# A change to a kernel

A Trainium2 kernel in raw Bass. Each change is traced through the code before it is run; then its result is given, and at the end why.

## The inputs

From the reference program:

~~~python
kernel_name = 'mk_metaformer_d2_conv_nhwc256_r4_02ba76'
~~~

The reference program's inputs, by name, type and shape:

~~~text
x: float32 [16, 16, 8, 64]
L0_conv_in_w: float32 [64, 192]
L0_conv_in_b: float32 [192]
L0_conv_out_w: float32 [64, 64]
L0_conv_out_b: float32 [64]
L0_conv_gamma: float32 [64]
L0_conv_beta: float32 [64]
L0_ffn_gate_w: float32 [64, 16]
L0_ffn_gate_b: float32 [16]
L0_ffn_w1: float32 [16, 64, 128]
L0_ffn_w2: float32 [16, 64, 128]
L0_ffn_w3: float32 [16, 128, 64]
L1_conv_in_w: float32 [64, 192]
L1_conv_in_b: float32 [192]
L1_conv_out_w: float32 [64, 64]
L1_conv_out_b: float32 [64]
L1_conv_gamma: float32 [64]
L1_conv_beta: float32 [64]
L1_ffn_Wg: float32 [64, 8]
L1_ffn_bg: float32 [8]
L1_ffn_W1: float32 [8, 64, 256]
L1_ffn_b1: float32 [8, 256]
L1_ffn_W2: float32 [8, 256, 64]
L1_ffn_b2: float32 [8, 64]
~~~

## The kernel

This version passes the check below. Parts that the changes do not touch are left out, as marked.

~~~python
import concourse.bass as bass
from concourse import mybir
from contextlib import ExitStack
H, W, B, D = 16, 16, 8, 64
P = 128
GB = 2
GROUPS = B // GB
LAYERS = 2
UNITS = LAYERS * GROUPS
TOK = GB * H * W
HALF = H * W // P
TILES = GB * HALF
SEQ = 16
NSEQ = TOK // SEQ
PAD = SEQ + 1
SCAN = NSEQ * PAD + 1
EXPERTS = (16, 8)
STEPS = EXPERTS
PAIRS = tuple(e // 2 for e in EXPERTS)
HID = 128
EPS_C = 1e-6
# ... lines 22 to 28 stand in the diff
def by_scalar(n, u):
    first, last = NORM_BY_SCALAR[n]
    return first <= u <= last
def by_scalar_up_to(n, u):
    return sum(by_scalar(n, v) for v in range(u + 1))
def steps_before(u):
    return sum(STEPS[layer(v)] for v in range(u))
def pairs_before(u):
    return steps_before(u) // 2
def adds_before(u):
    return pairs_before(u) - u
# ... lines 40 to 50 stand in the diff
A_PERIOD = 5
SECOND_FROM = 1
A_FROM = (-2, -2, -2, -2, -5, -2, -2, 1)
FIRST_GATES = 2
# ... lines 55 to 61 stand in the diff
    return next(c for c, (layer_, first, end) in enumerate(UP_CHUNKS) if layer_ == l and first <= e < end)
def schedule():
    slots = [(-1, j) for j in range(BEFORE)] + [(u, j) for u in range(UNITS) for j in range(SLOTS)]
    plan, me_before, me_last = {}, {}, None
    done = {p: [0] * UNITS for p in "ABEX"}
    at = {p: [-99] * UNITS for p in "ABEX"}
# ... lines 68 to 71 left out
    for n, (u, j) in enumerate(slots):
# ... lines 73 to 80 left out
        def may(p, v, after):
# ... lines 82 to 85 left out
            return n - at[p][v] >= (GAPS[layer(u)][p][done[p][v]] if u >= 0 else FIRST_GAP if v else 1)
# ... lines 87 to 90 left out
        elif e < UNITS and e <= u + 1:
            due = len(GAPS[0]["E"]) if e == u and j == 2 else ME_FROM + 1 if e == u + 1 and last_slot(u, j) else 0
            while may("E", e, [("B", e)]) or done["E"][e] < due:
# ... lines 94 to 98 left out
        b = current("B")
        if b < UNITS and may("B", b, [("A", b)]):
            go("B", b)
        for v in range(UNITS):
# ... lines 103 to 107 left out
            if may("A", v, [("X", v - GROUPS)] if v >= GROUPS else []):
# ... lines 109 to 113 left out
    assert current("A") == current("B") == current("E") == UNITS and current("X") == UNITS - 1
# ... lines 115 to 120 left out
def metaformer(nc, x, L0_conv_in_w, L0_conv_in_b, L0_conv_out_w, L0_conv_out_b, L0_conv_gamma, L0_conv_beta,
# ... lines 122 to 132 left out
    x_rows = x.rearrange("(f h) w b d -> (h w) f (b d)", f=HALF)
    out_rows = out.rearrange("(f h) w b d -> (h w) f (b d)", f=HALF)
    before, beside, me_before = schedule()
    ctx = ExitStack()
    with ctx:
        def sb(name, shape, dt=fp32):
            return ctx.enter_context(nc.sbuf_tensor(name, shape, dt))
        def sem(name):
            return ctx.enter_context(nc.semaphore(name))
        ident = sb("ident", [P, P])
        iota_i = sb("iota_i", [P, 16], i32)
        iota = sb("iota", [P, 16])
        over_d = sb("over_d", [P, D])
        minus_half = sb("minus_half", [P, TILES])
        rows = sb("rows", [P, HALF, GROUPS, GB, D])
        in_raw = sb("in_raw", [P, LAYERS, 3 * D])
        in_wide = sb("in_wide", [P, 3, P])
# ... lines 150 to 156 stand in the diff
        columns = sb("columns", [P, 5, LAYERS])
        half_bias = sb("half_bias", [P, 3, LAYERS])
        expert_rows = sb("expert_rows", [20, P])
        expert_bias = sb("expert_bias", [P, 20])
        gate_bias = sb("gate_bias", [P, LAYERS, 16])
        up_raw = sb("up_raw", [P, 16, 2, HID])
        up_hi0 = sb("up_hi0", [P, 16, 2, HID], fp32r)
        up_lo0 = sb("up_lo0", [P, 16, 2, HID], fp32r)
        up_hi1 = sb("up_hi1", [P, 8, 2, HID], fp32r)
        up_lo1 = sb("up_lo1", [P, 8, 2, HID], fp32r)
        down0 = sb("down0", [P, 16, D])
        down1 = sb("down1", [P, 8, 2, D])
        stats = {n: sb(f"stats_{n}", [P, TILES, 6]) for n in "abe"}
# ... lines 170 to 177 stand in the diff
        tanh_i = sb("tanh_i", [P, TOK])
        tanh_o = sb("tanh_o", [P, TOK])
        value_i = sb("value_i", [P, TOK])
        lam_w = sb("lam_w", [P, SCAN])
        lam_h = sb("lam_h", [P, SCAN])
        add_w = sb("add_w", [P, SCAN])
# ... lines 184 to 190 stand in the diff
        best_at = sb("best_at", [P, TILES, 8], u32)
        best_atf = sb("best_atf", [P, TILES, 2])
        margin = sb("margin", [P, TILES])
        tanh_m = sb("tanh_m", [P, TILES])
        shares = sb("shares", [P, TILES, 2])
        pick = sb("pick", [P, 2, TILES, 16])
        gates = sb("gates", [P, TILES, 16])
        gates_t = sb("gates_t", [16, TOK])
        gates_b = sb("gates_b", [P, 2, 8, TOK])
        silu_h = sb("silu_h", [P, 2, TOK])
        hidden = sb("hidden", [P, 4, 2, TOK])
        weighted = sb("weighted", [P, 2, TOK])
        total = sb("total", [P, 2, TOK])
        gates_dram = nc.dram_tensor("gates_dram", (UNITS, 16, TOK), fp32, kind="Internal").ap()
# ... lines 205 to 216 stand in the diff
            return t[:, 0:NSEQ * PAD].rearrange("p (s n) -> p s n", n=PAD)[:, :, 1:PAD]
        def by_image(ap):
            return ap.rearrange("p (i s) n -> p i s n", i=GB)
        def turned(ap):
            return ap.rearrange("p (i s) n -> p i n s", i=GB)
        def square(t):
            return t.rearrange("p (i s n) -> p i s n", i=GB, s=H)
        s_x = [sem("rows_loaded_first"), sem("rows_loaded_others")]
        s_small = [sem(f"conv_weights_loaded{l}") for l in range(LAYERS)]
        s_up = [sem(f"up_loaded{c}") for c in range(len(UP_CHUNKS))]
        s_down = [sem(f"down_loaded{l}") for l in range(LAYERS)]
        s_in = [sem(f"in_weights_loaded{l}") for l in range(LAYERS)]
# ... lines 229 to 235 stand in the diff
        s_wide = sem("vectors_widened")
        s_bias_products = sem("bias_products")
        s_biases = sem("biases_ready")
        s_conv_w = sem("in_weights_split")
        s_out_w = sem("out_weights_ready")
        s_hi = sem("up_high_parts")
        s_split = sem("up_pairs_split")
        s_vturn = sem("vectors_turned")
        s_columns = sem("columns_ready")
        s_dve = sem("vector_chain")
# ... lines 246 to 256 stand in the diff
        s_tanh_o = sem("tanh_o_ready")
        s_lam = sem("lambdas_ready")
        s_add_w = sem("row_inputs_ready")
        s_add_h = sem("column_inputs_ready")
        s_scan_w = sem("row_scans_done")
        s_scan_h = sem("column_scans_done")
        s_sum_w = sem("row_scans_summed")
        s_sum_h = sem("column_scans_summed")
# ... lines 265 to 271 stand in the diff
        s_pick = sem("best_marked")
        s_tm = sem("margin_tanh")
        s_gates = sem("gates_ready")
        s_gateturn = sem("gates_turned")
        s_gatec = sem("gates_copied")
        s_gsent = [sem(f"gates_sent{k}") for k in range(2)]
# ... lines 278 to 291 left out
        N0 = steps_before(GROUPS)
# ... lines 293 to 297 left out
        def each_slot(u):
            per = SLOTS // STEPS[layer(u)]
            for i in range(STEPS[layer(u)]):
                yield i, [s for j in range(per) for s in beside[u][per * i + j]]
        def group_rows(u):
            return rows[:, :, u % GROUPS, :, :].rearrange("p f i d -> p i f d")
        def by_tile(t):
            return t.rearrange("p (i f) d -> p i f d", i=GB)
# ... lines 306 to 309 left out
        def _(sp):
            def load_rows(first, end, s):
                sp.dma_start(rows[:, :, first:end, :, :].rearrange("p f g i d -> p f (g i d)"),
                             x_rows[:, :, first * GB * D:end * GB * D]).then_inc(s, 16)
            def load_up(c):
                l, first, end = UP_CHUNKS[c]
                e = slice(first, end)
                for k in range(2):
                    part = slice(k * D, (k + 1) * D)
                    if l == 0:
                        for n, w in enumerate((L0_ffn_w1, L0_ffn_w2)):
                            sp.dma_start(up_raw[part, e, n, :], w[e, :, :].rearrange("e d h -> d e h")).then_inc(s_up[c], 16)
                    else:
                        sp.dma_start(up_raw[part, e, :, :],
# ... lines 324 to 329 left out
            def load_conv(l):
                sp.dma_start(out_raw[:, l, :], conv_out_w[l]).then_inc(s_small[l], 16)
# ... lines 332 to 336 left out
            for l in range(LAYERS):
                load_vector(l, 0, conv_in_b[l], s_in_b)
            for l in range(LAYERS):
                for i, src in enumerate((gamma[l], beta[l], conv_out_b[l], gate_b[l])):
                    load_vector(l, (3 + i) * D, src, s_vectors)
            load_rows(1, GROUPS, s_x[1])
# ... lines 343 to 354 left out
            def broadcast_gates(u):
                sp.wait_ge(s_gatec, u + 1)
                e = EXPERTS[layer(u)]
# ... lines 358 to 363 left out
                for first, end, s in loads:
                    for k in range(2):
                        sp.dma_start(gates_b[k * D:(k + 1) * D, u % 2, first:end, :],
                                     by_pair[k:k + 1, first:end, :].broadcast_to([D, end - first, TOK])).then_inc(s, 16)
            def store_rows(u):
                g = u % GROUPS
                sp.wait_ge(s_exit, u + 1)
                sp.dma_start(out_rows[:, :, g * GB * D:(g + 1) * GB * D],
                             rows[:, :, g, :, :].rearrange("p f i d -> p f (i d)")).then_inc(s_out, 16)
            for u in range(UNITS):
# ... lines 374 to 376 left out
                if u >= GROUPS + 2:
# ... lines 378 to 380 left out
            sp.wait_ge(s_out, 16 * GROUPS)
        @block.gpsimd
        def _(pool):
            chain = [0]
            def link(ins):
                chain[0] += 1
                ins.then_inc(s_pool, 1)
                pool.wait_ge(s_pool, chain[0])
            nc.gpsimd.memset(vectors[:, :], 0.0).then_inc(s_zeroed, 1)
            link(nc.gpsimd.memset(ident[:, :], 0.0))
            nc.gpsimd.affine_select(out=ident[:, :], in_=ident[:, :], compare_op=ALU.not_equal, fill=1.0, base=0,
                                    pattern=[[-1, P]], channel_multiplier=1).then_inc(s_const, 1)
            link(nc.gpsimd.iota(iota_i[:, :], [[1, 16]], base=0, channel_multiplier=0))
            pool.wait_ge(s_const, 1)
            by_channel = ident[:, :].rearrange("p (h d e) -> p h d e", d=2, e=2)
            nc.gpsimd.tensor_tensor(over_d[:, :].rearrange("p (h e) -> p h e", e=2), by_channel[:, :, 0, :],
                                    by_channel[:, :, 1, :], ALU.add).then_inc(s_const, 1)
            nc.gpsimd.tensor_copy(iota[:, :], iota_i[:, :]).then_inc(s_const, 1)
            link(nc.gpsimd.memset(minus_half[:, :], -0.5))
            for t in (lam_w, lam_h, add_w, add_h):
                last = nc.gpsimd.memset(t[:, 0:SCAN:PAD], 0.0)
# ... lines 402 to 412 stand in the diff
                last.then_inc(s_rstd[n], 1)
            def split_up(pair):
                hi, lo = (up_hi0, up_lo0) if pair < 8 else (up_hi1, up_lo1)
                e = slice(2 * pair % 16, 2 * pair % 16 + 2)
                pool.wait_ge(s_hi, pair + 1)
                wait_up(pool, pair)
                nc.gpsimd.tensor_tensor(lo[:, e, :, :], up_raw[:, e, :, :], hi[:, e, :, :].bitcast(fp32),
                                        ALU.subtract).then_inc(s_split, 1)
            def scans(u, k):
                if k == 0:
                    make_rstd("a", u, EPS_C)
                elif k == 8:
# ... lines 425 to 427 left out
                    nc.gpsimd.tensor_tensor(square(gated[:, :]), by_image(body(fwd_w)), by_image(body(rev_w)),
                                            ALU.add).then_inc(s_sum_w, 1)
                elif k == 9 and u >= SUMS_BY_VECTOR:
                    pool.wait_ge(s_scan_h, u + 1)
                    link(nc.gpsimd.tensor_tensor(body(fwd_h), body(fwd_h), body(rev_h), ALU.add))
# ... lines 433 to 441 stand in the diff
                    make_rstd("e", u, EPS_T)
                elif k == 7:
                    pool.wait_ge(s_tm, u + 1)
                    nc.gpsimd.tensor_scalar(shares[:, :, 0], tanh_m[:, :], 0.5, 0.5, ALU.mult, ALU.add)
                    link(nc.gpsimd.tensor_scalar(shares[:, :, 1], tanh_m[:, :], -0.5, 0.5, ALU.mult, ALU.add))
                    pool.wait_ge(s_pick, u + 1)
                    p, share = pick[:, :, :, 0:e], shares[:, :, :].rearrange("p t k -> p k t").unsqueeze(3)
                    link(nc.gpsimd.tensor_tensor(p, p, share.broadcast_to([P, 2, TILES, e]), ALU.mult))
                    if u:
                        pool.wait_ge(s_gateturn, u)
                    nc.gpsimd.tensor_tensor(gates[:, :, 0:e], pick[:, 0, :, 0:e], pick[:, 1, :, 0:e],
                                            ALU.add).then_inc(s_gates, 1)
            def add_pair(u, i):
# ... lines 455 to 461 left out
                nc.gpsimd.tensor_tensor(t, t, weighted[:, q % 2, :], ALU.add).then_inc(s_sum, 1)
            def stages(slot):
                for part, u, k in slot:
                    if part == "A":
                        scans(u, k)
                    elif part == "B":
                        conv(u, k)
                    elif part == "E":
# ... lines 470 to 474 left out
            for u in range(UNITS):
                for i, slot in each_slot(u):
                    if i % 2 == 0:
                        if i >= 4:
                            add_pair(u, i // 2 - 2)
                        elif u:
                            add_pair(u - 1, PAIRS[layer(u - 1)] + i // 2 - 2)
# ... lines 482 to 490 left out
        def _(act):
            def round_up(pair):
# ... lines 493 to 495 left out
                nc.scalar.activation(hi[:, e, :, :], up_raw[:, e, :, :], ACT.Copy).then_inc(s_hi, 1)
            def normalise(n, u, tile):
                if not by_scalar(n, u):
                    return
                act.wait_ge(s_rstd[n], u + 1)
                if u:
                    act.wait_ge(s_turn[n], u)
                for t in range(TILES):
# ... lines 504 to 511 stand in the diff
            def scans(u, k):
                l = layer(u)
                if k == 1:
                    normalise("a", u, group_rows(u))
                elif k == 3:
                    act.wait_ge(s_turn["a"], u + 1)
                    if u:
                        act.wait_ge(s_proj, 3 * u)
                    nc.scalar.activation(conv_z[:, :], MA[:, :], ACT.Copy).then_inc(s_z["a"], 1)
                elif k == 4:
# ... lines 522 to 525 left out
                    else:
                        act.wait_ge(s_columns, 1)
                    nc.scalar.activation(tanh_f[:, :], MA[:, :], ACT.Tanh, bias=half_bias[:, F_B, l:l + 1],
                                         scale=0.5).then_inc(s_tanh_f, 1)
                elif k == 5:
# ... lines 531 to 533 left out
                    nc.scalar.activation(tanh_i[:, :], MA[:, :], ACT.Tanh, bias=half_bias[:, I_B, l:l + 1], scale=0.5)
                    nc.scalar.activation(value_i[:, :], MA[:, :], ACT.Identity,
                                         bias=column(l, I_B)).then_inc(s_value, 1)
                elif k == 6:
# ... lines 538 to 543 left out
                    nc.scalar.activation(by_image(body(lam_w)), square(tanh_f[:, :]), ACT.Copy, bias=0.5,
                                         scale=0.5).then_inc(s_lam, 1)
                    act.wait_ge(s_proj, 3 * u + 3)
                    nc.scalar.activation(tanh_o[:, :], MA[:, :], ACT.Tanh, bias=half_bias[:, O_B, l:l + 1],
                                         scale=0.5).then_inc(s_tanh_o, 1)
                elif k == 7:
                    act.wait_ge(s_add_w, u + 1)
                    if u:
                        act.wait_ge(s_scan_h, u)
# ... lines 553 to 567 stand in the diff
                if k == 1:
                    normalise("e", u, group_rows(u))
                elif k == 3:
                    act.wait_ge(s_turn["e"], u + 1)
                    if u >= 2:
                        act.wait_ge(s_upb, steps_before(u - 1))
                    nc.scalar.activation(tok_z[:, u % 2, :], ME[:, :], ACT.Copy).then_inc(s_z["e"], 1)
# ... lines 575 to 579 left out
                elif k == 8:
# ... lines 581 to 583 left out
                    nc.scalar.activation(gates_t[0:e, :], ME[0:e, :], ACT.Copy).then_inc(s_gatec, 1)
            def step(u, i):
# ... lines 586 to 588 left out
                if layer(u) == 0:
# ... lines 590 to 592 left out
                else:
                    if n == N0:
                        act.wait_ge(s_biases, 1)
                    act.wait_ge(s_dn, (n - 4) // 2 + 1)
                    nc.scalar.activation(hidden[:, n % 4, 0, :], UP[:, a, :], ACT.Gelu,
                                         bias=expert_bias[:, 2 * i:2 * i + 1]).then_inc(s_hid1a, 1)
                    act.wait_ge(s_upb, n + 1)
                    nc.scalar.activation(hidden[:, n % 4, 1, :], UP[:, a + 1, :], ACT.Gelu,
                                         bias=expert_bias[:, 2 * i + 1:2 * i + 2]).then_inc(s_hid1, 1)
            def stages(slot):
# ... lines 603 to 610 stand in the diff
                stages(slot)
                for pair in pairs_split_at(j):
                    round_up(pair)
            for u in range(UNITS):
                for i, slot in each_slot(u):
                    step(u, i)
# ... lines 617 to 623 left out
        def _(dve):
            chain = [0]
            def link(ins):
                chain[0] += 1
                ins.then_inc(s_dve, 1)
                dve.wait_ge(s_dve, chain[0])
            def turned_vectors(first, end):
                return DOWN[:, first * LAYERS:end * LAYERS].rearrange("p (w l) -> p w l", l=LAYERS)
            def widen_in_biases():
                dve.wait_ge(s_in_b, 16 * LAYERS)
# ... lines 634 to 640 left out
            def in_biases():
                dve.wait_ge(s_vturn, 1)
                nc.vector.tensor_copy(columns[:, 0:3, :], turned_vectors(0, 3))
                nc.vector.tensor_scalar(half_bias[:, :, :], turned_vectors(0, 3), 0.5, None,
                                        ALU.mult).then_inc(s_columns, 1)
            def widen_vectors():
                dve.wait_ge(s_vectors, 16 * 4 * LAYERS)
                both = wide[:, GAMMA:BETA + 1, :].rearrange("p w (k d) -> p w k d", k=2)
# ... lines 649 to 652 left out
            def vectors_ready():
                dve.wait_ge(s_vturn, 2)
                nc.vector.tensor_copy(columns[:, 3:5, :], turned_vectors(3, 5)).then_inc(s_columns, 1)
            def in_weights(l):
# ... lines 657 to 660 left out
                    nc.vector.tensor_copy(fog[:, OUTPUT, e:P:2], in_raw[:, l, D:2 * D])
                    d = e
                    last = nc.vector.tensor_copy(
                        fog[:, INPUT, :].rearrange("p (h d e) -> p h d e", d=2, e=2)[:, :, d, :],
                        in_raw[:, l, 0:D].rearrange("p (h e) -> p h e", e=2))
                link(last)
# ... lines 667 to 681 stand in the diff
            def make_moments(n, u, tile):
# ... lines 683 to 708 stand in the diff
                else:
                    dve.wait_ge(s_rstd[n], u + 1)
                    dve.wait_ge(s_norm[n], u + 1)
                    link(nc.vector.tensor_tensor(norm[n][:, :, :], norm[n][:, :, :],
                                                 rstd[n][:, :].unsqueeze(2).broadcast_to([P, TILES, D]), ALU.mult))
                    link(nc.vector.tensor_copy(high.bitcast(fp32r), norm[n][:, :, :]))
                nc.vector.tensor_tensor(low, norm[n][:, :, :], high, ALU.subtract).then_inc(s_parts[n], 1)
            def scans(u, k):
                if k == 0:
                    if u < GROUPS:
                        dve.wait_ge(s_x[min(u, 1)], 16)
                    else:
                        dve.wait_ge(s_exit, u - GROUPS + 1)
                    make_moments("a", u, group_rows(u))
                elif k == 2:
                    make_parts("a", u)
                elif k == 6:
                    dve.wait_ge(s_value, u + 1)
                    link(nc.vector.scalar_tensor_tensor(value_i[:, :], tanh_i[:, :], 1.0, value_i[:, :],
                                                        ALU.add, ALU.mult))
# ... lines 729 to 734 left out
                    nc.vector.scalar_tensor_tensor(by_image(body(add_w)), square(tanh_f[:, :]), 1.0,
                                                   square(value_i[:, :]), ALU.subtract, ALU.mult).then_inc(s_add_w, 1)
                elif k == 7:
# ... lines 738 to 741 left out
                    nc.vector.tensor_tensor_scan(fwd_w[:, 0:SCAN - 1], lam_w[:, 0:SCAN - 1], add_w[:, 0:SCAN - 1],
                                                 0.0, ALU.mult, ALU.add)
                    nc.vector.tensor_tensor_scan(rev_w[:, SCAN - 1:0:-1], lam_w[:, SCAN - 1:0:-1],
                                                 add_w[:, SCAN - 1:0:-1], 0.0, ALU.mult, ALU.add).then_inc(s_scan_w, 1)
                elif k == 8:
# ... lines 747 to 750 left out
                    nc.vector.tensor_tensor_scan(fwd_h[:, 0:SCAN - 1], lam_h[:, 0:SCAN - 1], add_h[:, 0:SCAN - 1],
                                                 0.0, ALU.mult, ALU.add)
                    nc.vector.tensor_tensor_scan(rev_h[:, SCAN - 1:0:-1], lam_h[:, SCAN - 1:0:-1],
                                                 add_h[:, SCAN - 1:0:-1], 0.0, ALU.mult, ALU.add).then_inc(s_scan_h, 1)
                elif k == 9 and u < SUMS_BY_VECTOR:
                    dve.wait_ge(s_scan_h, u + 1)
                    link(nc.vector.tensor_tensor(body(fwd_h), body(fwd_h), body(rev_h), ALU.add))
                    dve.wait_ge(s_sum_w, u + 1)
                    nc.vector.tensor_tensor(square(gated[:, :]), square(gated[:, :]), turned(body(fwd_h)),
                                            ALU.add).then_inc(s_sum_h, 1)
                elif k == 10:
                    dve.wait_ge(s_sum_h, u + 1)
                    dve.wait_ge(s_tanh_o, u + 1)
                    nc.vector.scalar_tensor_tensor(gated[:, :], tanh_o[:, :], 1.0, gated[:, :],
                                                   ALU.add, ALU.mult).then_inc(s_gated, 1)
            def conv(u, k):
# ... lines 767 to 779 stand in the diff
                if k == 0:
                    dve.wait_ge(s_conv, u + 1)
                    make_moments("e", u, group_rows(u))
                elif k == 2:
                    make_parts("e", u)
                elif k == 5:
                    dve.wait_ge(s_lg, u + 1)
                    if u == 0:
                        dve.wait_ge(s_biases, 1)
                    link(nc.vector.tensor_tensor(
                        logits[:, :, 0:e], ME[:, 0:TILES * e].rearrange("p (t e) -> p t e", t=TILES),
                        gate_bias[:, l, 0:e].unsqueeze(1).broadcast_to([P, TILES, e]), ALU.add))
                    for t in range(TILES):
                        last = nc.vector.max(best[:, t, :], logits[:, t, 0:e])
                    link(last)
                    nc.vector.tensor_tensor(margin[:, :], best[:, :, 0], best[:, :, 1], ALU.subtract).then_inc(s_margin, 1)
                    for t in range(TILES):
                        last = nc.vector.max_index(best_at[:, t, :], best[:, t, :], logits[:, t, 0:e])
                    link(last)
                    link(nc.vector.tensor_copy(best_atf[:, :, :], best_at[:, :, 0:2]))
                    if u:
                        dve.wait_ge(s_gates, u)
                    else:
                        dve.wait_ge(s_const, 3)
                    places = iota[:, 0:e].unsqueeze(1).unsqueeze(1).broadcast_to([P, 2, TILES, e])
                    at = best_atf[:, :, :].rearrange("p t k -> p k t").unsqueeze(3).broadcast_to([P, 2, TILES, e])
                    nc.vector.tensor_tensor(pick[:, :, :, 0:e], places, at, ALU.is_equal).then_inc(s_pick, 1)
            def leave(u, k):
                if k == 1:
                    dve.wait_ge(s_xturn, u + 1)
                    dve.wait_ge(s_conv, u + 1)
                    r = group_rows(u)
                    m = tiles(ME[:, :])
                    link(nc.vector.tensor_tensor(r, r, by_tile(m[:, :, 0:D]), ALU.add))
                    nc.vector.tensor_tensor(r, r, by_tile(m[:, :, D:P]), ALU.add).then_inc(s_exit, 1)
            def step(u, i):
                if layer(u):
# ... lines 817 to 822 left out
                nc.vector.tensor_tensor(hidden[:, n % 4, 0, :], silu_h[:, n % 2, :], UP[:, 2 * (n % 2) + 1, :],
                                        ALU.mult).then_inc(s_hid0, 1)
            def weigh_pair(u, i):
# ... lines 826 to 842 left out
                if layer(u) == 0:
                    nc.vector.tensor_tensor(dst, DOWN[:, :], g, ALU.mult).then_inc(s_pm, 1)
                else:
                    nc.vector.scalar_tensor_tensor(dst, DOWN[:, :], expert_bias[:, 16 + i:17 + i], g,
                                                   ALU.add, ALU.mult).then_inc(s_pm, 1)
            def stages(slot):
                for part, u, k in slot:
                    if part == "A":
                        scans(u, k)
                    elif part == "B":
                        conv(u, k)
                    elif part == "E":
# ... lines 855 to 861 stand in the diff
                        weigh_pair(u, i // 2 - 2)
                    elif u:
                        weigh_pair(u - 1, PAIRS[layer(u - 1)] + i // 2 - 2)
            for j, slot in enumerate(before):
                stages(slot)
                if j == 1:
                    in_weights(0)
                elif j == 2:
                    widen_in_biases()
                elif j == 3:
                    in_biases()
                elif j == 4:
# ... lines 874 to 888 stand in the diff
            for i in (-2, -1):
                weigh_pair(UNITS - 1, PAIRS[1] + i)
            leave(UNITS - 1, 1)
        @block.tensor
        def _(pe):
# ... lines 894 to 896 left out
            def turn(dst, src, k=P):
                return nc.tensor.transpose(dst, src, ident[0:k, 0:k])
            def turn_vectors(first, end, count):
                pe.wait_ge(s_wide, count)
                for which in range(first, end):
                    last = turn(DOWN[:, which * LAYERS:(which + 1) * LAYERS], wide[:, which, :], LAYERS)
                last.then_inc(s_vturn, 1)
            def small_products():
# ... lines 905 to 912 stand in the diff
                    nc.tensor.matmul(DOWN[:, l * D:(l + 1) * D], row, vectors[:, 5 * D:6 * D], start=False, stop=True)
                    nc.tensor.matmul(DOWN[:, GATE_AT + 16 * l:GATE_AT + 16 * (l + 1)], row,
                                     vectors[:, 6 * D:6 * D + 16], start=True, stop=True)
                turn(DOWN[:, EXPERT_AT:EXPERT_AT + 20], expert_rows[:, :], 20).then_inc(s_bias_products, 1)
            def turn_parts(n, u, dst):
                pe.wait_ge(s_parts[n], u + 1)
                for t in range(TILES):
                    last = turn(dst[:, t * P:(t + 1) * P], parts[n][:, t, :, :].rearrange("p k d -> p (k d)"))
                last.then_inc(s_turn[n], 1)
            def wait_me(part, u):
                if me_before[part, u]:
                    was, v = me_before[part, u]
                    pe.wait_ge(s_gatec if was == "E" else s_exit, v + 1)
            def scans(u, k):
                l = layer(u)
# ... lines 928 to 931 left out
                elif k == 4:
                    pe.wait_ge(s_z["a"], u + 1)
                    if u in (0, GROUPS):
# ... lines 935 to 941 left out
                    product(MA[:, :], in_hi[:, l, OUTPUT, :], in_lo[:, l, OUTPUT, :], conv_z[:, :]).then_inc(s_proj, 1)
            def conv(u, k):
                l = layer(u)
                if k == 0:
                    pe.wait_ge(s_gated, u + 1)
# ... lines 947 to 974 stand in the diff
                if k == 3:
                    wait_me("E", u)
                    turn_parts("e", u, ME)
                elif k == 4:
                    pe.wait_ge(s_z["e"], u + 1)
                    if u in (0, GROUPS):
# ... lines 981 to 985 left out
                elif k == 8:
                    pe.wait_ge(s_gates, u + 1)
                    for t in range(TILES):
                        last = turn(ME[0:e, t * P:(t + 1) * P], gates[:, t, 0:e])
                    last.then_inc(s_gateturn, 1)
            def leave(u, k):
                if k == 0:
                    pe.wait_ge(s_sum, adds_before(u + 1))
                    wait_me("X", u)
                    for t in range(TILES):
                        last = turn(ME[:, t * P:(t + 1) * P], total[:, u % 2, t * P:(t + 1) * P])
# ... lines 997 to 1002 left out
            def up(u, i):
                n = steps_before(u) + i
                a = 2 * (n % 2)
                if i == 0:
                    pe.wait_ge(s_z["e"], u + 1)
                if i % 2 == 0 and u in (0, GROUPS):
                    pe.wait_ge(s_split, 8 * layer(u) + i // 2 + 1)
                hi, lo = (up_hi1, up_lo1) if layer(u) else (up_hi0, up_lo0)
# ... lines 1011 to 1017 left out
            def down(u, i):
# ... lines 1019 to 1022 left out
                else:
                    pe.wait_ge(s_biases, 1)
                if i == 0 and u in (0, GROUPS):
                    pe.wait_ge(s_down[layer(u)], 16)
                chunks = 1 + layer(u)
                for j in range(chunks):
                    for k in range(2):
                        w = down1[:, 2 * i + k, j, :] if layer(u) else down0[:, 2 * i + k, :]
                        last = nc.tensor.matmul(DOWN[k * D:(k + 1) * D, :], w, hidden[:, (2 * q + k) % 4, j, :],
                                                start=(j == 0), stop=(j == chunks - 1))
                last.then_inc(s_dn, 1)
            def stages(slot):
                for part, u, k in slot:
                    if part == "A":
                        scans(u, k)
                    elif part == "B":
                        conv(u, k)
                    elif part == "E":
# ... lines 1041 to 1043 left out
            pe.wait_ge(s_const, 1)
            def down_due_pair(u, i):
                if i % 2:
                    if i >= LAG:
                        down(u, (i - LAG) // 2)
                    elif u:
                        down(u - 1, PAIRS[layer(u - 1)] - 1)
            for j, slot in enumerate(before):
                if j == 3:
                    pe.wait_ge(s_const, 1)
# ... lines 1054 to 1059 stand in the diff
            for u in range(UNITS):
                for i, slot in each_slot(u):
                    if layer(u) == 0:
                        up(u, i)
                        stages(slot)
                        down_due_pair(u, i)
# ... lines 1066 to 1075 left out
def kernel(**inputs):
# ... lines 1077 to 1086 left out
    args.append(nc.dram_tensor("out_dram", (H, W, B, D), _mybir.dt.float32, kind="ExternalOutput").ap())
# ... lines 1088 to 1090 left out
~~~

## The check

Each version is built for the chip and then run in the instruction-level simulator with its race detector on. The run must end, and the outputs must be finite and agree with the reference within bounds. A version can fail by a data race, a semaphore race, a deadlock, NaN or inf, wrong values, a read of memory that it has not written, or a refusal by the build. The simulator fills memory that was never written with NaN and refuses most reads of bytes that still belong to an earlier tile.

## Change 1, to the kernel above

~~~diff
--- before.py
+++ after.py
@@ -22,7 +22,7 @@
 EPS_T = 1e-5
 SCALE = -8.0
 SUMS_BY_VECTOR = 4
-NORM_BY_SCALAR = {"a": (4, 7), "b": (3, 4), "e": (0, 2)}
+NORM_BY_SCALAR = {"a": (4, 7), "e": (0, 2)}
 LAG = 3
 def layer(u):
     return u // GROUPS
@@ -40,11 +40,11 @@
 UP_CHUNKS = ((0, 0, 4), (0, 4, 16), (1, 0, 8))
 SLOTS = 16
 GAPS = ({"A": (1, 3, 2, 1, 1, 1, 2, 1, 2, 1, 3),
-         "B": (1, 3, 3, 1, 1, 2),
+         "B": (1, 3),
          "E": (1, 2, 1, 1, 1, 1, 1, 1, 3),
          "X": (1, 1)},
         {"A": (1, 3, 2, 1, 1, 1, 2, 2, 2, 2, 1),
-         "B": (1, 2, 2, 1, 3, 1),
+         "B": (1, 3),
          "E": (1, 4, 1, 1, 2, 1, 1, 1, 1),
          "X": (1, 1)})
 FIRST_GAP = 1
@@ -55,7 +55,7 @@
 X_FROM = 6
 ME_FROM = 3
 BEFORE = 21
-BIASES_AT = 12
+BIASES_AT = 9
 SPLIT_FROM, SPLIT_STEP, SPLIT_LEAD = 18, 3, 4
 def chunk(pair):
     l, e = pair // PAIRS[0], 2 * (pair % PAIRS[0])
@@ -150,7 +150,10 @@
         in_hi = sb("in_hi", [P, LAYERS, 3, P], fp32r)
         in_lo = sb("in_lo", [P, LAYERS, 3, P], fp32r)
         out_raw = sb("out_raw", [D, LAYERS, D])
-        out_scaled = sb("out_scaled", [D + 1, LAYERS, D])
+        out_scaled = sb("out_scaled", [D, LAYERS, D])
+        centred_d = sb("centred_d", [D, P])
+        heads_w = sb("heads_w", [P, LAYERS, 2, D])
+        conv_bias = sb("conv_bias", [P, LAYERS, D])
         gate_raw = sb("gate_raw", [P, LAYERS, 16])
         vectors = sb("vectors", [LAYERS, 6 * D + 16])
         wide = sb("wide", [LAYERS, 5, P])
@@ -170,8 +173,9 @@
         moments = {n: sb(f"moments_{n}", [P, TILES, 2]) for n in "abe"}
         spread = {n: sb(f"spread_{n}", [P, TILES]) for n in "abe"}
         rstd = {n: sb(f"rstd_{n}", [P, TILES]) for n in "abe"}
-        shift = {n: sb(f"shift_{n}", [P, TILES]) for n in "abe"}
-        norm = {n: sb(f"norm_{n}", [P, TILES, D]) for n in "abe"}
+        shift = {n: sb(f"shift_{n}", [P, TILES]) for n in "ae"}
+        norm = {n: sb(f"norm_{n}", [P, TILES, D]) for n in "ae"}
+        conv_y = sb("conv_y", [P, TILES, D])
         parts = {n: sb(f"parts_{n}", [P, TILES, 2, D]) for n in "ae"}
         conv_z = sb("conv_z", [P, TOK], fp32r)
         tanh_f = sb("tanh_f", [P, TOK])
@@ -184,7 +188,6 @@
         add_h = sb("add_h", [P, SCAN])
         fwd_w, rev_w, fwd_h, rev_h = (sb(n, [P, SCAN]) for n in ("fwd_w", "rev_w", "fwd_h", "rev_h"))
         gated = sb("gated", [P, TOK])
-        heads_z = sb("heads_z", [D + 1, TOK])
         tok_z = sb("tok_z", [P, 2, TOK], fp32r)
         logits = sb("logits", [P, TILES, 16])
         best = sb("best", [P, TILES, 8])
@@ -205,12 +208,12 @@
         UP = ctx.enter_context(nc.psum_tensor("UP", [P, 4, TOK], fp32))
         DOWN = ctx.enter_context(nc.psum_tensor("DOWN", [P, TOK], fp32))
         MA, MB, ME = (ctx.enter_context(nc.psum_tensor(n, [P, TOK], fp32)) for n in ("MA", "MB", "ME"))
-        heads = MB[:, 0:TILES * D].rearrange("p (i f d) -> p i f d", i=GB, f=HALF)
+        heads, outputs = (MB[:, :].rearrange("p (t k d) -> p t k d", k=2, d=D)[:, :, k, :] for k in range(2))
         F_B, O_B, I_B, GAMMA, BETA = range(5)
         def column(l, which, n=P):
             return columns[0:n, which, l:l + 1]
         FORGET, INPUT, OUTPUT = range(3)
-        GATE_AT, EXPERT_AT = LAYERS * D, LAYERS * (D + 16)
+        GATE_AT, EXPERT_AT, HEADS_AT = LAYERS * D, LAYERS * (D + 16), LAYERS * (D + 16) + 32
         def tiles(t):
             return t.rearrange("p (t n) -> p t n", t=TILES)
         def body(t):
@@ -229,7 +232,10 @@
         s_in_b = sem("in_biases_loaded")
         s_vectors = sem("vectors_loaded")
         s_expert_rows = sem("expert_rows_loaded")
-        s_ones = sem("row_of_ones_ready")
+        s_centred = sem("centring_matrix_ready")
+        s_over = sem("head_sums_turned")
+        s_heads_w = sem("output_products")
+        s_biased = sem("output_bias_added")
         s_zeroed = sem("vector_rows_zeroed")
         s_const = sem("constants_ready")
         s_pads = sem("pads_zeroed")
@@ -246,11 +252,11 @@
         s_pool = sem("pool_chain")
         s_stats = {n: sem(f"moments_ready_{n}") for n in "abe"}
         s_rstd = {n: sem(f"rstd_ready_{n}") for n in "abe"}
-        s_high = {n: sem(f"high_parts_by_scalar_{n}") for n in "abe"}
-        s_norm = {n: sem(f"normalised_{n}") for n in "abe"}
-        s_parts = {n: sem(f"norm_parts_ready_{n}") for n in "abe"}
-        s_turn = {n: sem(f"norm_turned_{n}") for n in "abe"}
-        s_z = {n: sem(f"norm_columns_ready_{n}") for n in "abe"}
+        s_high = {n: sem(f"high_parts_by_scalar_{n}") for n in "ae"}
+        s_norm = {n: sem(f"normalised_{n}") for n in "ae"}
+        s_parts = {n: sem(f"norm_parts_ready_{n}") for n in "ae"}
+        s_turn = {n: sem(f"norm_turned_{n}") for n in "ae"}
+        s_z = {n: sem(f"norm_columns_ready_{n}") for n in "ae"}
         s_proj = sem("projections_done")
         s_tanh_f = sem("tanh_f_ready")
         s_value = sem("value_i_ready")
@@ -265,7 +271,6 @@
         s_gated = sem("gated_ready")
         s_gturn = sem("gated_turned")
         s_heads = sem("heads_ready")
-        s_y = sem("conv_output_product")
         s_conv = sem("conv_residual_done")
         s_lg = sem("logits_product")
         s_margin = sem("margin_ready")
@@ -402,11 +407,13 @@
             last.then_inc(s_pads, 1)
             def make_rstd(n, u, eps):
                 pool.wait_ge(s_stats[n], u + 1)
-                if u:
+                if u and n == "b":
+                    pool.wait_ge(s_conv, u)
+                elif u:
                     pool.wait_ge(s_turn[n], u)
                 link(nc.gpsimd.tensor_scalar(spread[n][:, :], moments[n][:, :, 1], eps, None, ALU.add))
                 last = nc.gpsimd.tensor_tensor(rstd[n][:, :], spread[n][:, :], minus_half[:, :], ALU.pow)
-                if by_scalar(n, u):
+                if n != "b" and by_scalar(n, u):
                     link(last)
                     link(nc.gpsimd.tensor_tensor(shift[n][:, :], moments[n][:, :, 0], rstd[n][:, :], ALU.mult))
                     last = nc.gpsimd.tensor_scalar(shift[n][:, :], shift[n][:, :], -1.0, None, ALU.mult)
@@ -433,9 +440,17 @@
                     pool.wait_ge(s_sum_w, u + 1)
                     nc.gpsimd.tensor_tensor(square(gated[:, :]), square(gated[:, :]), turned(body(fwd_h)),
                                             ALU.add).then_inc(s_sum_h, 1)
+            def add_bias(u):
+                if u == 0:
+                    pool.wait_ge(s_biases, 1)
+                pool.wait_ge(s_norm["a"], u + 1)
+                r = group_rows(u)
+                bias = conv_bias[:, layer(u), :].unsqueeze(1).broadcast_to([P, TILES, D])
+                nc.gpsimd.tensor_tensor(r, r, by_tile(bias), ALU.add).then_inc(s_biased, 1)
             def conv(u, k):
                 if k == 0:
                     make_rstd("b", u, SCALE * SCALE * EPS_T)
+                    add_bias(u)
             def entry(u, k):
                 e = EXPERTS[layer(u)]
                 if k == 0:
@@ -504,8 +519,6 @@
                     last = nc.scalar.activation(norm[n][:, t, :], tile[:, t // HALF, t % HALF, :], ACT.Identity,
                                                 bias=shift[n][:, t:t + 1], scale=rstd[n][:, t:t + 1])
                 last.then_inc(s_norm[n], 1)
-                if n == "b":
-                    return
                 act.wait_ge(s_norm[n], u + 1)
                 nc.scalar.activation(parts[n][:, :, 0, :].bitcast(fp32r), norm[n][:, :, :],
                                      ACT.Copy).then_inc(s_high[n], 1)
@@ -553,15 +566,6 @@
                     nc.scalar.activation(turned(body(add_h)), by_image(body(add_w)), ACT.Copy).then_inc(s_add_h, 1)
                     nc.scalar.activation(turned(body(lam_h)), square(tanh_f[:, :]), ACT.Copy, bias=0.5,
                                          scale=0.5).then_inc(s_lam, 1)
-            def conv(u, k):
-                l = layer(u)
-                if k == 1:
-                    normalise("b", u, heads)
-                elif k == 3:
-                    act.wait_ge(s_turn["b"], u + 1)
-                    if u:
-                        act.wait_ge(s_y, u)
-                    nc.scalar.activation(heads_z[0:D, :], MB[0:D, :], ACT.Copy).then_inc(s_z["b"], 1)
             def entry(u, k):
                 l = layer(u)
                 e = EXPERTS[l]
@@ -603,8 +607,6 @@
                 for part, u, k in slot:
                     if part == "A":
                         scans(u, k)
-                    elif part == "B":
-                        conv(u, k)
                     elif part == "E":
                         entry(u, k)
             for j, slot in enumerate(before):
@@ -667,15 +669,22 @@
                 link(nc.vector.tensor_copy(in_hi[:, l, :, :], fog[:, :, :]))
                 nc.vector.tensor_tensor(in_lo[:, l, :, :], fog[:, :, :], in_hi[:, l, :, :].bitcast(fp32),
                                         ALU.subtract).then_inc(s_conv_w, 1)
+            def centring():
+                dve.wait_ge(s_over, 1)
+                nc.vector.tensor_scalar(centred_d[:, :], MB[0:D, 0:P], 1.0 / D, None,
+                                        ALU.subtract).then_inc(s_centred, 1)
+                for l in range(LAYERS):
+                    nc.vector.tensor_copy(heads_w[:, l, 0, :], over_d[:, :])
             def out_weights(l):
                 dve.wait_ge(s_small[l], 16 * 3)
-                dve.wait_ge(s_columns, 2)
-                nc.vector.tensor_scalar(out_scaled[0:D, l, :], out_raw[:, l, :], column(l, GAMMA, D), -1.0,
+                nc.vector.tensor_scalar(out_scaled[:, l, :], out_raw[:, l, :], column(l, GAMMA, D), -1.0,
                                         ALU.mult, ALU.mult).then_inc(s_out_w, 1)
             def biases_ready():
                 dve.wait_ge(s_bias_products, 1)
-                nc.vector.tensor_copy(out_scaled[D:D + 1, :, :],
-                                      DOWN[D:D + 1, 0:LAYERS * D].rearrange("p (l d) -> p l d", d=D))
+                nc.vector.tensor_copy(conv_bias[:, :, :],
+                                      DOWN[:, 0:LAYERS * D].rearrange("p (l d) -> p l d", d=D))
+                nc.vector.tensor_copy(heads_w[:, :, 1, :],
+                                      DOWN[:, HEADS_AT:HEADS_AT + LAYERS * D].rearrange("p (l d) -> p l d", d=D))
                 nc.vector.tensor_copy(gate_bias[:, :, :],
                                       DOWN[:, GATE_AT:GATE_AT + 16 * LAYERS].rearrange("p (l e) -> p l e", e=16))
                 nc.vector.tensor_copy(expert_bias[:, :], DOWN[:, EXPERT_AT:EXPERT_AT + 20]).then_inc(s_biases, 1)
@@ -683,26 +692,19 @@
                 if u:
                     dve.wait_ge(s_rstd[n], u)
                 for t in range(TILES):
-                    last = nc.vector.bn_stats(stats[n][:, t, :], tile[:, t // HALF, t % HALF, :])
+                    last = nc.vector.bn_stats(stats[n][:, t, :],
+                                              tile[:, t, :] if n == "b" else tile[:, t // HALF, t % HALF, :])
                 link(last)
                 for t in range(TILES):
                     last = nc.vector.bn_aggr(moments[n][:, t, :], stats[n][:, t, :])
                 last.then_inc(s_stats[n], 1)
-                if not by_scalar(n, u):
+                if n != "b" and not by_scalar(n, u):
                     dve.wait_ge(s_stats[n], u + 1)
                     if u:
                         dve.wait_ge(s_turn[n], u)
                     mean = moments[n][:, :, 0:1].broadcast_to([P, TILES, D])
                     nc.vector.tensor_tensor(by_tile(norm[n]), tile, by_tile(mean), ALU.subtract).then_inc(s_norm[n], 1)
             def make_parts(n, u):
-                if n == "b":
-                    if not by_scalar(n, u):
-                        dve.wait_ge(s_rstd[n], u + 1)
-                        dve.wait_ge(s_norm[n], u + 1)
-                        nc.vector.tensor_tensor(norm[n][:, :, :], norm[n][:, :, :],
-                                                rstd[n][:, :].unsqueeze(2).broadcast_to([P, TILES, D]),
-                                                ALU.mult).then_inc(s_parts[n], 1)
-                    return
                 high, low = parts[n][:, :, 0, :], parts[n][:, :, 1, :]
                 if by_scalar(n, u):
                     dve.wait_ge(s_high[n], by_scalar_up_to(n, u))
@@ -767,13 +769,13 @@
                 if k == 0:
                     dve.wait_ge(s_gturn, u + 1)
                     make_moments("b", u, heads)
-                elif k == 2:
-                    make_parts("b", u)
-                elif k == 5:
-                    dve.wait_ge(s_y, u + 1)
+                elif k == 1:
+                    dve.wait_ge(s_rstd["b"], u + 1)
+                    link(nc.vector.tensor_tensor(conv_y[:, :, :], outputs,
+                                                 rstd["b"][:, :].unsqueeze(2).broadcast_to([P, TILES, D]), ALU.mult))
+                    dve.wait_ge(s_biased, u + 1)
                     r = group_rows(u)
-                    nc.vector.tensor_tensor(r, r, by_tile(MB[:, 0:TILES * D].rearrange("p (t d) -> p t d", t=TILES)),
-                                            ALU.add).then_inc(s_conv, 1)
+                    nc.vector.tensor_tensor(r, r, by_tile(conv_y), ALU.add).then_inc(s_conv, 1)
             def entry(u, k):
                 l = layer(u)
                 e = EXPERTS[l]
@@ -855,7 +857,6 @@
                         entry(u, k)
                     else:
                         leave(u, k)
-            nc.vector.memset(heads_z[D:D + 1, :], 1.0).then_inc(s_ones, 1)
             def weigh_due_pair(u, i):
                 if i % 2 == 0:
                     if i >= 4:
@@ -874,15 +875,16 @@
                     widen_vectors()
                 elif j == 6:
                     vectors_ready()
-                    out_weights(0)
+                    centring()
+                    dve.wait_ge(s_columns, 2)
+                    for l in range(LAYERS):
+                        out_weights(l)
                 elif j == BIASES_AT + 1:
                     biases_ready()
             for u in range(UNITS):
                 for i, slot in each_slot(u):
                     if u == 1 and i == 3:
                         in_weights(1)
-                    elif u == 1 and i == 7:
-                        out_weights(1)
                     weigh_due_pair(u, i)
                     stages(slot)
                     step(u, i)
@@ -905,8 +907,12 @@
                 pe.wait_ge(s_columns, 2)
                 pe.wait_ge(s_vectors, 16 * 4 * LAYERS)
                 pe.wait_ge(s_expert_rows, 32)
+                pe.wait_ge(s_centred, 1)
+                pe.wait_ge(s_out_w, LAYERS)
                 for l in range(LAYERS):
                     pe.wait_ge(s_small[l], 16 * 3)
+                    nc.tensor.matmul(DOWN[:, HEADS_AT + l * D:HEADS_AT + (l + 1) * D], centred_d[:, :],
+                                     out_scaled[:, l, :], start=True, stop=True)
                     row = ident[0:LAYERS, l:l + 1].broadcast_to([LAYERS, P])
                     nc.tensor.matmul(DOWN[:, l * D:(l + 1) * D], column(l, BETA, D).broadcast_to([D, P]),
                                      out_raw[:, l, :], start=True, stop=False)
@@ -947,28 +953,12 @@
                     if u:
                         pe.wait_ge(s_conv, u)
                     else:
-                        pe.wait_ge(s_const, 2)
+                        pe.wait_ge(s_biases, 1)
+                    weights = heads_w[:, l, :, :].rearrange("p k d -> p (k d)")
                     for t in range(TILES):
-                        last = nc.tensor.matmul(MB[:, t * D:(t + 1) * D], gated[:, t * P:(t + 1) * P], over_d[:, :],
+                        last = nc.tensor.matmul(MB[:, t * P:(t + 1) * P], gated[:, t * P:(t + 1) * P], weights,
                                                 start=True, stop=True)
                     last.then_inc(s_gturn, 1)
-                elif k == 3:
-                    pe.wait_ge(s_norm["b"], u + 1)
-                    if not by_scalar("b", u):
-                        pe.wait_ge(s_parts["b"], u + 1 - by_scalar_up_to("b", u))
-                    for t in range(TILES):
-                        last = turn(MB[0:D, t * P:(t + 1) * P], norm["b"][:, t, :])
-                    last.then_inc(s_turn["b"], 1)
-                elif k == 4:
-                    pe.wait_ge(s_z["b"], u + 1)
-                    if u in (0, GROUPS):
-                        pe.wait_ge(s_ones, 1)
-                        pe.wait_ge(s_out_w, l + 1)
-                        pe.wait_ge(s_biases, 1)
-                    for t in range(TILES):
-                        last = nc.tensor.matmul(MB[:, t * D:(t + 1) * D], heads_z[:, t * P:(t + 1) * P],
-                                                out_scaled[:, l, :], start=True, stop=True)
-                    last.then_inc(s_y, 1)
             def entry(u, k):
                 l = layer(u)
                 e = EXPERTS[l]
@@ -1054,6 +1044,8 @@
                     turn_vectors(0, 3, 1)
                 elif j == 5:
                     turn_vectors(3, 5, 2)
+                    pe.wait_ge(s_const, 2)
+                    turn(MB[0:D, 0:P], over_d[:, :]).then_inc(s_over, 1)
                 elif j == BIASES_AT:
                     small_products()
                 stages(slot)
~~~

### Trace

1. The diff, hunk by hunk.
- `NORM_BY_SCALAR` loses "b".
- `GAPS["B"]` shrinks from six entries to two.
- `BIASES_AT` goes from 12 to 9.
- `out_scaled` becomes [64, 2, 64]. New: `centred_d` [64,128], `heads_w` [128,2,2,64], `conv_bias` [128,2,64], `conv_y` [128,4,64]. Gone: `shift_b`, `norm_b`, `heads_z`.
- `heads`/`outputs` become two interleaved views of MB, and `HEADS_AT` is a new column range of DOWN.
- Semaphores: `s_centred`, `s_over`, `s_heads_w`, `s_biased` are added. `s_ones`, `s_y` and the "b" members of `s_high`, `s_norm`, `s_parts`, `s_turn`, `s_z` go.
- Pool: `make_rstd` branches for "b"; `add_bias` is new.
- ACT: its `conv` goes.
- DVE: `centring` is new; `out_weights`, `biases_ready`, `make_moments`, `make_parts` and `conv` change; both `out_weights` calls now run at j=6.
- PE: `small_products` gains a product, `conv` keeps only k=0 with 128 columns, and j=5 gains a transpose into MB.

2. Schedule. `done[p][v]` indexes the gaps, so A has steps 0..10 and B now has steps 0 and 1. The consumers agree: PE and Pool handle B k=0, DVE handles k=0 and k=1. No handler is left for a k that no longer occurs. A shorter B lets E start earlier, and `due` forces E no sooner than before.

3. Do the biases arrive in time? PE `conv` k=0, u=0 now waits `s_biases` 1, and the DVE produces it after `stages(slot)` at j=10. Each step of A(0) takes at least one slot, so k=10 falls at j=10 or later. The B block stands before the A loop within a slot, so B(0,0) falls at j=11 or later. The DVE's own wait `s_gturn` 1 at j≥11 therefore stands behind `biases_ready`. Pool's `add_bias(0)` wait is at j≥11 too. No cycle here.

4. Setup chain. PE at j=5 waits `s_const` 2 and transposes `over_d` to MB[0:64, 0:128]. DVE at j=6 waits `s_vturn` 2, then `s_over` 1, then `s_columns` 2, which its own `vectors_ready` supplies, then `s_small[0]` and `s_small[1]`. PE at j=9 waits `s_centred` 1 and `s_out_w` 2, both produced by the DVE at j=6. The DVE at j=10 waits `s_bias_products`, raised by PE at j=9. Each of these waits between PE and DVE looks back to an earlier slot. The SP order of `load_conv(1)` is left out; `small_products` already needed both loads in the prelude, before the first high-part rounding. Nothing printed makes SP wait on a DVE step after j=6 ahead of these loads.

5. Algebra. Each row of `over_d` holds a single 1 among 64 columns, so subtracting the column mean gives `over_d - 1/64`. `centring` computes exactly that on the transpose. With lhsT `centred_d` [64,128] and rhs `out_scaled` [64,64], the product is [128,64] = centred × (−gamma·W). Gated times this, times rstd, equals the old normalised heads times −gamma·W, since rstd is one value per token. Rstd still comes from the uncentred half `heads`, with the same eps. The bias was taken from row 64 of DOWN; lhsT there is broadcast to P columns, so all 128 rows hold it and `conv_bias` is right on each partition.

6. DOWN layout and bits. `GATE_AT`=128, `EXPERT_AT`=160 (ends 180), `HEADS_AT`=192, ending at 320 ≤ 512. Could the new `start=True` break an open accumulation? The PSUM page of the Trainium skill says such a matmul clears the whole bank's bits but not its data. The HEADS product comes before the bias pair of the same l, and the previous l's groups are closed. The `start=False` product directly follows its own `start=True`. Data survive.

7. First reads of new buffers. `heads_w[:, l, 0, :]` is written in `centring` for both l, `[:, :, 1, :]` in `biases_ready`, both before the DVE increment of `s_biases`. `conv_bias` is written there as well. The DVE queue is strict FIFO, and the increment rides on the last copy. `centred_d` is full [64,128] and carries its own increment. `over_d` reaches the DVE through `s_const` 2 → PE → `s_over`. All are written before read.

8. MB reuse. Views: 4 tiles × (64 heads + 64 outputs) = 512 columns, one bank, with four matmuls of N=128. For u=0, PE's write follows `s_biases`, which follows the DVE's read of the transposed matrix. For u=1 it waits `s_conv` 1, and the DVE raises that after the linked read of `outputs`, which itself follows `bn_stats`. For u=7, `s_conv` 7, same shape. PE and DVE never share the bank at once. MB's old `turn` and `s_y` products and ACT copy are all gone.

9. Statistics of "b". DVE at u waits `s_rstd["b"]` ≥ u before rewriting `stats` and `moments`. Pool waits `s_stats` u+1 and, for u≥1, `s_conv` u. `rstd["b"]` was last read by the linked `conv_y` multiply, ahead of `s_conv` u. So the wait that replaces `s_turn["b"]` covers the right reader. `shift["b"]` and `norm["b"]` are guarded by `n != "b"` in both functions, and no dictionary lookup on the missing keys remains in the printed lines.

10. The rows update on Pool is the delicate one: `add_bias` writes r while the A stage reads r. For u=0..3 the reader that raises `s_norm["a"]` is the DVE subtraction, after the linked `bn_stats`. For u=4..7 it is ACT: increment on the last of four activations, started after `s_rstd["a"]`, itself after the stats. So `s_norm["a"]` ≥ u+1 means all A readers are done. Can a different increment meet it? ACT at u=4 waits `s_turn["a"]` 4, behind the DVE increment for u=3, so the counts come in order. At u=4 the rows also had leave(0) writing them; DVE A k=0 waits `s_exit` 1 first, and the chain carries to Pool.

11. After it, DVE waits `s_biased` u+1 before `r += conv_y`, and E's moments wait `s_conv` u+1. RAW between Pool and DVE is closed by the semaphore; `conv_y` write to read is closed by `link`. The next write of `conv_y` follows `s_gturn` u+2, which follows `s_conv` u+1.

12. Legality. Pool touches only SBUF: rows and `conv_bias`, with a split zero-step dimension, at most four dims. DVE `conv_y` takes one PSUM input and one SBUF input; `centred_d` takes one PSUM input. The transpose source is [128,64] against a 128×128 identity, giving [64,128]. Weights merge as a contiguous [128,128].

13. Space per partition: added 512+1024+512+1024 = 3072 bytes; removed 2048+1024+16 = 3088. Semaphores: four added, seven removed. Neither grows.

14. Gated reuse. Could A(1) need `s_gturn` 1 before B(0,0), now later bound to `s_biases`? The guarding lines in Pool k=8 are left out. With `A_PERIOD` 5, A(1) k=8 should fall near j=13, past j=11; the start rule itself is left out.

15. Weighing. No fault is established. The riskiest access is Pool's in-place write of rows, closed by `pool.wait_ge(s_norm["a"], u + 1)` before it and `dve.wait_ge(s_biased, u + 1)` after it. Residual risk sits in the unseen schedule and in rounding that feeds the top-2 gate; both look mild. The forecast is a pass.

Verdict before the run: it passes the check (chance of passing: 85 in 100).

### Result

The version passed the check. It also gave the right result on a Trainium2 chip.

## Why change 1 passed

A near version deadlocked:

~~~text
DeadlockException: Deadlock detected!
simulate(): machine quiescent with 37 timeline(s) still parked — deadlock:
  core 0 I-1367: parked on SemWait { wait: SyncWait { sync_type: semaphore, id: 160, ant_name: Some("gated_turned"), wait_mode: sem_ge_imm, wait_value: Some(1), wait_reg: None }, receive_overhead_ns: 7 }
  core 0 I-183: parked on SemWait { wait: SyncWait { sync_type: semaphore, id: 133, ant_name: Some("moments_ready_b"), wait_mode: sem_ge_imm, wait_value: Some(1), wait_reg: None }, receive_overhead_ns: 35 }
[cut]
~~~

From that version to this one:

~~~diff
--- before.py
+++ after.py
@@ -56,5 +56,5 @@
 ME_FROM = 3
 BEFORE = 21
-BIASES_AT = 12
+BIASES_AT = 9
 SPLIT_FROM, SPLIT_STEP, SPLIT_LEAD = 18, 3, 4
 def chunk(pair):
~~~

The fragile place is the PE queue in the prelude. After its wait on `s_gated`, `conv` k=0 for u=0 now has `pe.wait_ge(s_biases, 1)`, where the old code had `pe.wait_ge(s_const, 2)`. The biases need `small_products()` on PE at j = `BIASES_AT`, then `biases_ready()` on the DVE at j = `BIASES_AT + 1`, after that slot's `stages(slot)`.

In the prelude a part's steps are at least one slot apart, and B stands before A within a slot, so B(0,0) can come no earlier than j=11. `BIASES_AT = 9` puts both calls at 9 and 10, before it.

With 12, a B(0,0) at slot 11 makes PE wait for `s_biases` before reaching its own `small_products()`. The DVE likewise waits in `dve.wait_ge(s_gturn, u + 1)` before `biases_ready()`. The message shows `gated_turned` parked at 1 (likely this DVE wait) and `moments_ready_b` parked at 1 (the Pool wait in `make_rstd`, starved by the DVE). The PE wait is likely among the cut entries. Slot 11 itself rests on left-out schedule lines, but this constant is the only difference between the versions.

The rule, from the code and the message: an in-order queue must issue the producer of a count before waiting on anything that depends on it. The run on a chip passed too.

The trace in hindsight. Step 3 decided it: it placed `biases_ready` at j=10 and B(0,0) at j=11 or later. The pass and the near version's deadlock both agree with this. Step 4 supplied the other half, `small_products` at j=9. Step 15 ranked the Pool write of rows as riskiest; the near version shows the start-up order was at least as delicate, though the rows waits do close.

Steps resting on left-out lines or a guess: step 3 (the body of `may` and the A rule), step 4 (when SP issues `load_conv(1)`), step 14 (the guard on `gated` and "near j=13"). The result settles that these do not deadlock or race in the simulator, and the rounding doubt of step 15.

To carry over. When a change makes an early step of a static schedule wait on a set-up result, compare the slot where each queue issues that result's producers with the first slot where the same queue waits on it or on its consumers, counting whether the set-up call stands before or after `stages(slot)`.
